# A change to a kernel

A Trainium2 kernel in Tile for eight cores. Each change is traced through the code before it is run; then its result is given, and at the end why.

## The inputs

From the reference program:

~~~python
kernel_name = 'mk_sandwich_d1_jaxref_r8_494994'
~~~

The reference program's inputs, by name, type and shape, before any split over the cores:

~~~text
L0_attn_x: bfloat16 [4, 1024, 128]
L0_attn_w_down_q: bfloat16 [64, 128]
L0_attn_w_down_kv: bfloat16 [64, 128]
L0_attn_w_up_q: bfloat16 [1024, 64]
L0_attn_w_up_k: bfloat16 [1024, 64]
L0_attn_w_up_v: bfloat16 [1024, 64]
L0_attn_w_out: bfloat16 [128, 1024]
L0_attn_ln_scale: bfloat16 [128]
L0_attn_ln_bias: bfloat16 [128]
L0_ffn_router_kernel_DE: bfloat16 [128, 8]
L0_ffn_kernel_gating_EDF: bfloat16 [8, 128, 256]
L0_ffn_kernel_up_EDF: bfloat16 [8, 128, 256]
L0_ffn_kernel_down_EFD: bfloat16 [8, 256, 128]
~~~

## The kernel

This version passes the check below.

~~~python
import numpy as np
from concourse import bass, mybir
dt = mybir.dt
F16, BF, F32 = dt.float16, dt.bfloat16, dt.float32
ACT = mybir.ActivationFunctionType
ALU = mybir.AluOpType
PSUM = bass.MemoryType.PSUM
EPS = 1e-5
NJ = 4
OWN_POS = [0, 1, 6, 7]
PAR_POS = [2, 3, 4, 5]
SEGS = [(256, 256), (0, 128), (128, 128), (512, 256), (768, 256)]
def input_shard_spec():
    return {"L0_attn_x": (("core_a", "core_b"), None, None)}
def _tables():
    inv = 1.0 / 10000.0 ** (np.arange(0, 64, 2, dtype=np.float32) / 64)
    fr = np.outer(np.arange(1024, dtype=np.float32), inv)
    cos = np.concatenate([np.cos(fr), np.cos(fr)], -1)[:, ::2].T
    sin = np.concatenate([np.sin(fr), np.sin(fr)], -1)[:, ::2].T
    C = np.concatenate([cos, cos, cos, cos], 0)
    S = np.concatenate([-sin, sin, -sin, sin], 0)
    tab = np.stack([C, S], 1)
    rope = np.zeros((2, 128, 2, 1024), np.float32)
    for half in range(2):
        for t in range(4):
            own = half * 512 + 4 * np.arange(128) + t
            par = (1 - half) * 512 + 4 * np.arange(128) + t
            rope[half, :, :, OWN_POS[t] * 128 : OWN_POS[t] * 128 + 128] = tab[:, :, own]
            rope[half, :, :, PAR_POS[t] * 128 : PAR_POS[t] * 128 + 128] = tab[:, :, par]
    perm = np.zeros((128, 256), np.float32)
    for h in range(2):
        for i in range(32):
            for two in range(2):
                row = h * 64 + 2 * i + two
                perm[row, h * 64 + two * 32 + i] = 1
                perm[row, 128 + h * 64 + (1 - two) * 32 + i] = 1
    cst = np.concatenate([np.eye(128, dtype=np.float32), perm], 1)
    return rope.astype(np.float16), cst.astype(np.float16)
def kernel(tc, ins, outs):
    nc = tc.nc
    pre = "L0_attn_"
    out = outs[0]
    rope_np, cst_np = _tables()
    rope_d = nc.inline_tensor(rope_np, name="rope_tab")
    cst_d = nc.inline_tensor(cst_np, name="cst_tab")
    x_d = ins[pre + "x"]
    import contextlib
    st = contextlib.ExitStack()
    with st:
        cp = st.enter_context(tc.tile_pool(name="const", bufs=1))
        wp = st.enter_context(tc.tile_pool(name="work", bufs=4))
        pS = st.enter_context(tc.tile_pool(name="pS", bufs=2, space=PSUM))
        pO = st.enter_context(tc.tile_pool(name="pO", bufs=1, space=PSUM))
        pM = st.enter_context(tc.tile_pool(name="pM", bufs=2, space=PSUM))
        pY = st.enter_context(tc.tile_pool(name="pY", bufs=1, space=PSUM))
        snd = [cp.tile([128, 2, 128], F16, name=f"snd{k}") for k in range(2)]
        rcv = [cp.tile([128, 8, 256], F16, name=f"rcv{k}") for k in range(2)]
        mine = cp.tile([128, 4, 128], BF, name="mine")
        PIECES = [(0, 1), (1, 1), (2, 2)]
        every = [cp.tile([128, 8, n * 128], BF, name=f"every{t}") for t, n in PIECES]
        cc = st.enter_context(
            tc.collective(
                replica_groups=[list(range(8))],
                shared_outs=[r[:] for r in rcv] + [e[:] for e in every],
                sems=5,
            )
        )
        st.enter_context(tc.manual_schedule())
        def mm(o, l, r, start=True, stop=True, **kw):
            return nc.tensor.matmul(o, l, r, start=start, stop=stop, **kw)
        def bank(tag="m", dtype=F32):
            if tag == "m":
                return pM.tile([128, 512 if dtype == F32 else 1024], dtype, name="bm", tag="m")
            return {"Y": Y, "pt": Y[:, 256:512].bitcast(F16), "ptb": Y[:, 256:512].bitcast(BF), "ao": Y[:, 128:256], "py": Y[:, 0:128]}[tag]
        Y = pY.tile([128, 512], F32, name="Y")
        held = set()
        def lock(name):
            while name in held:
                yield "hop"
            held.add(name)
        pid = nc.sync.partition_id()
        half = nc.sync.snap(pid & 1)
        ppid = nc.gpsimd.partition_id()
        ph = nc.gpsimd.snap(1 - (ppid & 1))
        pr = nc.s_assert_within(ppid >> 1, 0, 3)
        x_sb = cp.tile([128, 8, 128], BF, name="x_sb")
        cst = cp.tile([128, 384], F16, name="cst")
        rope = cp.tile([128, 2, 1024], F16, name="rope")
        xo = x_d[0, bass.ds(half * 512, 512), :].rearrange("(p t) d -> p t d", t=4)
        xp = x_d[0, bass.ds((1 - half) * 512, 512), :].rearrange("(p t) d -> p t d", t=4)
        nc.sync.dma_start(out=x_sb[:, 0:2, :], in_=xo[:, 0:2, :])
        nc.sync.dma_start(out=x_sb[:, 2:4, :], in_=xp[:, 0:2, :])
        epsh = cp.tile([128, 1], F32, name="epsh")
        nc.vector.memset(epsh[:], float(EPS * EPS / (1.0 + EPS)))
        dummy = cp.tile([128, 1], F32, name="dummy")
        nc.scalar.activation(dummy[:], epsh[:], ACT.Sqrt)
        wdn = cp.tile([128, 128], BF, name="wdn")
        nc.scalar.dma_start(out=cst[:], in_=cst_d[:, :])
        nc.scalar.dma_start(out=wdn[0:64, :], in_=ins[pre + "w_down_q"][:, :])
        nc.scalar.dma_start(out=wdn[64:128, :], in_=ins[pre + "w_down_kv"][:, :])
        sb2 = cp.tile([128, 2], BF, name="sb2")
        nc.scalar.dma_start(out=sb2[:, 0:1], in_=ins[pre + "ln_scale"][:].unsqueeze(1))
        nc.scalar.dma_start(out=sb2[:, 1:2], in_=ins[pre + "ln_bias"][:].unsqueeze(1))
        wqk = cp.tile([128, 4, 128], BF, name="wqk")
        phalf = nc.gpsimd.snap(ppid & 1)
        nc.gpsimd.dma_start(out=wqk[:, :, 0:64], in_=ins[pre + "w_up_q"][bass.ds(phalf * 512, 512), :].rearrange("(t p) c -> p t c", p=128))
        nc.gpsimd.dma_start(out=wqk[:, :, 64:128], in_=ins[pre + "w_up_k"][bass.ds(phalf * 512, 512), :].rearrange("(t p) c -> p t c", p=128))
        nc.sync.dma_start(out=x_sb[:, 4:6, :], in_=xp[:, 2:4, :])
        nc.sync.dma_start(out=x_sb[:, 6:8, :], in_=xo[:, 2:4, :])
        for a in range(2):
            nc.sync.dma_start(
                out=rope[:, :, 512 * a : 512 * a + 512],
                in_=rope_d[bass.ds(half, 1), :, :, 512 * a : 512 * a + 512].rearrange("o p a b -> p (o a) b"),
            )
        cka = cp.tile([128, 8, 65], F16, name="cka")
        ident = cst[:, 0:128]
        perm = cst[:, 128:384]
        identb = cp.tile([128, 128], BF, name="identb")
        nhalf = cp.tile([128, 4], F32, name="nhalf")
        wv = cp.tile([128, 4, 128], BF, name="wv")
        wT = [cp.tile([128, 4, 256], BF, name=f"wT{s}") for s in range(2)]
        kT = [cp.tile([128, 1024], F16, name=f"kT{j}") for j in range(NJ)]
        qT = [cp.tile([128, 4, 2, 256], F16, name=f"qT{j}") for j in range(NJ)]
        nc.vector.memset(wT[0][64:128], 0.0)
        nc.vector.memset(wT[1][0:64], 0.0)
        nc.gpsimd.memset(nhalf[:], -0.5)
        nc.gpsimd.memset(cka[:, :, 64:65], 1.0)
        for j in range(NJ):
            nc.gpsimd.memset(qT[j][64:128, :, 0, :], 0.0)
            nc.gpsimd.memset(qT[j][0:64, :, 1, :], 0.0)
        nc.gpsimd.memset(wv[:], 0.0)
        nc.gpsimd.tensor_copy(identb[:], ident)
        wdT = cp.tile([128, 128], F16, name="wdT")
        sbf = cp.tile([128, 2], F32, name="sbf")
        bet = cp.tile([128, 1], F32, name="bet")
        wdTu = cp.tile([128, 128], BF, name="wdTu")
        def down_weight():
            ps = bank("m")
            mm(ps[:, 0:128], wdn[:], ident)
            nc.scalar.copy(wdTu[:], ps[:, 0:128])
            nc.vector.tensor_copy(sbf[:], sb2[:])
            nc.vector.tensor_scalar(wdT[:], ps[:, 0:128], sbf[:, 0:1], float((1.0 + EPS) ** -0.5), ALU.mult, ALU.mult)
            mm(ps[:, 256:257], wdTu[:], sb2[:, 1:2])
            nc.vector.tensor_copy(bet[:], ps[:, 256:257])
        def up_weights(j2):
            ps = bank("m")
            for k in range(2):
                mm(ps[:, k * 256 : k * 256 + 256], wqk[:, 2 * j2 + k, :], perm)
            for s in range(2):
                r = slice(64 * s, 64 * s + 64)
                nc.scalar.copy(wT[s][r, 2 * j2 : 2 * j2 + 2, :].rearrange("p a b -> p (a b)"), ps[r, :])
        bsx = cp.tile([128, 8, 6], F32, name="bsx")
        mvx = cp.tile([128, 8, 2], F32, name="mvx")
        rh = cp.tile([128, 8], F32, name="rh")
        ry = cp.tile([128, 8], F32, name="ry")
        xn = cp.tile([128, 8, 128], F16, name="xn")
        xnT = cp.tile([128, 1024], F16, name="xnT")
        cT = cp.tile([128, 1024], F16, name="cT")
        def g_stats(g):
            for i in range(4 * g, 4 * g + 4):
                nc.vector.bn_stats(bsx[:, i, :], x_sb[:, i, :])
            for i in range(4 * g, 4 * g + 4):
                nc.vector.bn_aggr(mvx[:, i, :], bsx[:, i, :])
            s = slice(4 * g, 4 * g + 4)
            nc.scalar.activation(rh[:, s], mvx[:, s, 1], ACT.Sqrt, bias=epsh[:, 0:1])
            nc.vector.reciprocal(rh[:, s], rh[:, s])
        def g_norm(g):
            for i in range(4 * g, 4 * g + 4):
                nc.vector.tensor_scalar(xn[:, i, :], x_sb[:, i, :], mvx[:, i, 0:1], rh[:, i : i + 1], ALU.subtract, ALU.mult)
        def g_trans(g):
            pt = bank("pt")
            for i in range(4 * g, 4 * g + 4):
                nc.tensor.transpose(pt[:, (i % 4) * 128 : (i % 4) * 128 + 128], xn[:, i, :], ident)
            nc.scalar.copy(xnT[:, 512 * g : 512 * g + 512], pt)
        def g_lat(g):
            sl = slice(512 * g, 512 * g + 512)
            pc = bank("m")
            mm(pc[:], wdT[:], xnT[:, sl])
            nc.scalar.activation(cT[:, sl], pc[:], ACT.Identity, bias=bet[:, 0:1])
        def g_cka(g):
            pt = bank("pt")
            for i in range(4):
                c0 = 512 * g + i * 128
                nc.tensor.transpose(pt[:, i * 128 : i * 128 + 128], cT[:, c0 : c0 + 128], ident)
            nc.vector.tensor_copy(cka[:, 4 * g : 4 * g + 4, 0:64], pt[:, 0:512].rearrange("p (t c) -> p t c", t=4)[:, :, 64:128])
        ntag = [0]
        def unit(j, isk, u, eng=None, tags=("m", "m", "Y")):
            isk = int(isk)
            cs = slice(256 * u, 256 * u + 256)
            p = bank(tags[ntag[0] % len(tags)])
            ntag[0] += 1
            for s in range(2):
                mm(p[:, 256 * s : 256 * s + 256], wT[isk][:, j, 128 * s : 128 * s + 128], cT[:, cs])
            t = wp.tile([128, 2, 256], F16, name="rp", bufs=4)
            nc.vector.tensor_mul(t[:], p[:].rearrange("p (s c) -> p s c", s=2), rope[:, :, cs])
            e = eng or nc.gpsimd
            e2 = eng or nc.vector
            if isk:
                e.tensor_add(kT[j][:, cs], t[:, 0, :], t[:, 1, :])
            else:
                for h in range(2):
                    r = slice(64 * h, 64 * h + 64)
                    (e, e2)[h].tensor_add(qT[j][r, u, h, :], t[r, 0, :], t[r, 1, :])
        rl_all = cp.tile([128, 8, 8], F32, name="rl_all")
        blocks = []
        for si, (q0, C) in enumerate(SEGS):
            for j in range(NJ):
                nb = 4 if C == 256 else 2
                for b in range(nb):
                    blocks.append((si, q0, C, j, b, nb))
        Sb, Pb, Ob, Onb = {}, {}, {}, {}
        def QK(i):
            if i >= len(blocks):
                return
            si, q0, C, j, b, nb = blocks[i]
            S = Sb[i] = pS.tile([128, 1024], F32, name="S")
            nk = 512 // C
            u, o = q0 // 256, q0 % 256
            for kk in range(nk):
                kt = b * nk + kk
                mm(S[:, kk * 2 * C : kk * 2 * C + 2 * C], kT[j][:, kt * 128 : kt * 128 + 128], qT[j][:, u, :, o : o + C])
        def EXP(i):
            P = Pb[i] = wp.tile([128, 1024], BF, name="P")
            nc.scalar.activation(P[:], Sb.pop(i)[:], ACT.Exp, scale=0.125)
        def PV(i):
            si, q0, C, j, b, nb = blocks[i]
            nk, nq = 512 // C, C // 128
            P = Pb.pop(i)
            if b == 0:
                Ob[0] = pO.tile([128, 512], F32, name="O")
            Ov = Ob[0][:, 0 : 2 * nq * 66].rearrange("p (h t c) -> p h t c", h=2, t=nq)
            for kk in range(nk):
                kt = b * nk + kk
                for h in range(2):
                    for t in range(nq):
                        mm(
                            Ov[:, h, t, 0:65],
                            P[:, (2 * kk + h) * C + t * 128 : (2 * kk + h) * C + t * 128 + 128],
                            cka[:, kt, :],
                            start=(kt == 0 and h == 0 and t == 0),
                            stop=(kt == 7 and h == 1 and t == nq - 1),
                            skip_group_check=True,
                        )
            if b == nb - 1:
                if j == 0:
                    Onb[si] = wp.tile([128, nq, 512], F16, name="On", bufs=3)
                On = Onb[si]
                t0 = q0 // 128
                rl = rl_all[:, t0 : t0 + nq, 2 * j : 2 * j + 2].rearrange("p t h -> p h t")
                nc.vector.reciprocal(rl, Ov[:, :, :, 64])
                nc.vector.tensor_tensor(
                    On[:, :, j * 128 : j * 128 + 128].rearrange("p t (h c) -> p h t c", h=2),
                    Ov[:, :, :, 0:64],
                    rl.unsqueeze(3).to_broadcast([128, 2, nq, 64]),
                    ALU.mult,
                )
        wo = cp.tile([128, 512], BF, name="wo")
        M = cp.tile([128, 4, 128], F16, name="M")
        wr = cp.tile([128, 8], BF, name="wr")
        wg = cp.tile([128, 8, 256], BF, name="wg")
        wu = cp.tile([128, 8, 256], BF, name="wu")
        wdw = cp.tile([128, 8, 2, 128], BF, name="wdw")
        def late_loads():
            for t in (wo[0:1, 0:1], wr[0:1, 0:1], wg[0:1, 0, 0:1], wu[0:1, 0, 0:1], wdw[0:1, 0, 0, 0:1]):
                nc.vector.tensor_copy(t, cT[0:1, 1023:1024])
            nc.sync.dma_start(out=wo[:], in_=ins[pre + "w_out"][:, bass.ds(half * 512, 512)])
            wv_d = ins[pre + "w_up_v"][bass.ds(half * 512, 512), :].rearrange("(t h p) c -> h p t c", h=2, p=64)
            nc.sync.dma_start(out=wv[0:64, :, 0:64], in_=wv_d[0])
            nc.sync.dma_start(out=wv[64:128, :, 64:128], in_=wv_d[1])
            nc.sync.dma_start(out=wr[:], in_=ins["L0_ffn_router_kernel_DE"][:, :])
            nc.sync.dma_start(out=wg[:], in_=ins["L0_ffn_kernel_gating_EDF"][:, :, :].rearrange("e d f -> d e f"))
            nc.sync.dma_start(out=wu[:], in_=ins["L0_ffn_kernel_up_EDF"][:, :, :].rearrange("e d f -> d e f"))
            nc.sync.dma_start(out=wdw[:], in_=ins["L0_ffn_kernel_down_EFD"][:, :, :].rearrange("e (a p) d -> p e a d", p=128))
        y_sb = cp.tile([128, 4, 128], F32, name="y_sb")
        H = "hop"
        def build_M():
            for t in range(4):
                i = OWN_POS[t]
                nc.gpsimd.tensor_scalar(ry[:, t : t + 1], mvx[:, i, 1:2], EPS, None, ALU.add)
            nc.gpsimd.tensor_tensor(ry[:, 0:4], ry[:, 0:4], nhalf[:, 0:4], ALU.pow)
            woT = cp.tile([128, 4, 128], BF, name="woT")
            yield from lock("pt")
            for k in range(4):
                nc.tensor.transpose(bank("ptb")[:, k * 128 : k * 128 + 128], wo[:, k * 128 : k * 128 + 128], identb[:])
            yield H
            nc.vector.tensor_copy(woT[:].rearrange("p a b -> p (a b)"), bank("ptb"))
            held.discard("pt")
            yield H
            ps = bank("m")
            for k in range(4):
                mm(ps[:, k * 128 : k * 128 + 128], wv[:, k, :], woT[:, k, :])
            nc.vector.tensor_copy(M[:].rearrange("p a b -> p (a b)"), ps[:])
            for t in range(4):
                i = OWN_POS[t]
                nc.gpsimd.tensor_scalar(y_sb[:, t, :], x_sb[:, i, :], mvx[:, i, 0:1], ry[:, t : t + 1], ALU.subtract, ALU.mult)
        def out_proj(On, t):
            yield from lock("pt")
            pt = bank("pt")
            for j in range(NJ):
                nc.tensor.transpose(pt[:, j * 128 : j * 128 + 128], On[:, t, j * 128 : j * 128 + 128], ident)
            yield H
            OnT = wp.tile([128, 4, 128], F16, name="OnT")
            nc.vector.tensor_copy(OnT[:].rearrange("p a b -> p (a b)"), pt[:])
            held.discard("pt")
            yield H
            yield from lock("ao")
            ao_ps = bank("ao")
            for j in range(NJ):
                mm(ao_ps[:, 0:128], OnT[:, j, :], M[:, j, :], start=(j == 0), stop=(j == NJ - 1))
            yield H
        def send_partial(On, k):
            for t in range(2):
                yield from out_proj(On, t)
                nc.vector.tensor_copy(snd[k][:, t, :], bank("ao"))
                held.discard("ao")
                yield 200
            inc = cc.remote_dma_broadcast_einops(rcv[k][:], snd[k][:].rearrange("p t d -> p (t d)"), remote_sem=cc.sems[k], repeat="R p f -> S p R f")
            cc.wait_inc(cc.sems[k], inc, acquire=[rcv[k][:]])
        def add_partial(yr, t, n):
            r = rcv[t // 2][:].rearrange("p (a b) f -> p a b f", b=2)
            c = (t % 2) * 128
            rv = r[:, bass.ds(pr, 1), bass.ds(ph, 1), c : c + n * 128]
            y3 = y_sb[:, t : t + n, :].rearrange("p t d -> p (t d)")
            nc.gpsimd.tensor_add(yr[:].rearrange("p t d -> p (t d)").unsqueeze(1).unsqueeze(1), y3.unsqueeze(1).unsqueeze(1), rv)
        def publish(k):
            t, n = PIECES[k]
            sem = cc.sems[2 + k]
            inc = cc.remote_dma_broadcast_einops(every[k][:], mine[:, t : t + n, :].rearrange("p t d -> p (t d)"), remote_sem=sem, repeat="R p f -> S p R f")
            cc.wait_inc(sem, inc, acquire=[every[k][:]])
        def store(k):
            t, n = PIECES[k]
            ov = out[:, :, :].flatten_outer_dims().rearrange("(r p t) d -> p r t d", r=8, p=128)
            nc.sync.dma_start(out=ov[:, :, t : t + n, :], in_=every[k][:].rearrange("p r (t d) -> p r t d", t=n))
        def ln_rstd(src, res):
            bs = wp.tile([128, 6], F32, name="bs")
            mv = wp.tile([128, 2], F32, name="mv", bufs=8)
            r = wp.tile([128, 1], F32, name="r", bufs=8)
            nc.vector.bn_stats(bs[:], src)
            yield 200
            nc.vector.bn_aggr(mv[:], bs[:])
            yield 100
            nc.vector.tensor_scalar(r[:], mv[:, 1:2], EPS, None, ALU.add)
            nc.gpsimd.tensor_tensor(r[:], r[:], nhalf[:, 0:1], ALU.pow)
            res[:] = [mv[:, 0:1], r[:]]
            yield H
            yield H
        def tail(On, ti, t):
            yr = wp.tile([128, 1, 128], F32, name="yr")
            add_partial(yr, t, 1)
            yield from out_proj(On, ti)
            ao = wp.tile([128, 128], F32, name="ao")
            nc.vector.tensor_add(ao[:], bank("ao"), yr[:, 0, :])
            held.discard("ao")
            yield 200
            st_ = []
            yield from ln_rstd(ao[:], st_)
            x1 = wp.tile([128, 128], F32, name="x1")
            nc.vector.tensor_scalar(x1[:], ao[:], st_[0], st_[1], ALU.subtract, ALU.mult)
            yield 256
            nc.vector.tensor_add(x1[:], x1[:], x_sb[:, OWN_POS[t], :])
            yield 200
            yield from ln_rstd(x1[:], st_)
            th = wp.tile([128, 128], F16, name="th")
            nc.vector.tensor_scalar(th[:], x1[:], st_[0], st_[1], ALU.subtract, ALU.mult)
            yield H
            yield from lock("pt")
            pt = bank("pt")
            nc.tensor.transpose(pt[:, 0:128], th[:], ident)
            yield H
            tT = wp.tile([128, 128], F16, name="tT")
            nc.vector.tensor_copy(tT[:], pt[:, 0:128])
            held.discard("pt")
            yield H
            yield from lock("ao")
            mm(bank("ao")[:, 0:8], tT[:], wr[:])
            W = wp.tile([128, 8], F32, name="W")
            def router():
                yield H
                lg = wp.tile([128, 8], F32, name="lg")
                nc.vector.tensor_copy(lg[:], bank("ao")[:, 0:8])
                held.discard("ao")
                yield 70
                srt = wp.tile([128, 8], F32, name="srt")
                nc.vector.max(srt[:], lg[:])
                yield 70
                nm = wp.tile([128, 1], F32, name="nm")
                nc.vector.tensor_scalar(nm[:], srt[:, 0:1], -1.0, None, ALU.mult)
                yield H
                ex = wp.tile([128, 8], F32, name="ex")
                sm = wp.tile([128, 1], F32, name="sm")
                nc.scalar.activation(ex[:], srt[:], ACT.Exp, bias=nm[:, 0:1], accum_out=sm[:, 0:1])
                yield H
                d = wp.tile([128, 1], F32, name="d")
                nc.vector.reciprocal(sm[:], sm[:])
                yield 70
                nc.vector.scalar_tensor_tensor(d[:], ex[:, 1:2], -1.0, sm[:], ALU.add, ALU.mult)
                yield H
                tt = wp.tile([128, 1], F32, name="tt")
                nc.scalar.activation(tt[:], d[:], ACT.Tanh, scale=-0.5)
                yield H
                w2 = wp.tile([128, 2], F32, name="w2")
                W2 = wp.tile([128, 8], F32, name="W2")
                nc.vector.tensor_scalar(w2[:, 0:1], tt[:], -0.25, 0.25, ALU.mult, ALU.add)
                nc.vector.tensor_scalar(w2[:, 1:2], tt[:], 0.5, None, ALU.mult)
                yield 140
                nc.vector.tensor_scalar(W2[:], lg[:], srt[:, 1:2], w2[:, 0:1], ALU.is_ge, ALU.mult)
                nc.vector.tensor_scalar(W[:], lg[:], srt[:, 0:1], w2[:, 1:2], ALU.is_equal, ALU.mult)
                yield 140
                nc.vector.tensor_add(W[:], W[:], W2[:])
                yield H
                state["w"] = True
            state = {}
            bg.append(router())
            yield from lock("experts")
            acc = wp.tile([128, 128], F32, name="acc")
            pgu, tg, hh = {}, {}, {}
            for e in range(9):
                if e < 8:
                    p = pgu[e] = bank("m")
                    for f in range(2):
                        mm(p[:, f * 128 : f * 128 + 128], wg[:, e, f * 128 : f * 128 + 128], tT[:])
                    for f in range(2):
                        mm(p[:, 256 + f * 128 : 384 + f * 128], wu[:, e, f * 128 : f * 128 + 128], tT[:])
                    tg[e] = wp.tile([128, 256], F16, name="tg")
                    nc.scalar.activation(tg[e][:], p[:, 0:256], ACT.Tanh, scale=0.5)
                if e >= 1:
                    p, t_ = pgu.pop(e - 1), tg.pop(e - 1)
                    nc.vector.scalar_tensor_tensor(t_[:], t_[:], 1.0, p[:, 0:256], ALU.add, ALU.mult)
                    yield 330
                    hh[e - 1] = wp.tile([128, 256], F16, name="hh", bufs=9)
                    nc.vector.tensor_mul(hh[e - 1][:], t_[:], p[:, 256:512])
                    yield 330
                yield H
            while not state.get("w"):
                yield H
            pys = []
            acc1 = wp.tile([128, 128], F32, name="acc1")
            for a in range(3):
                if a < 2:
                    pys.append(bank("m"))
                    for n in range(4 * a, 4 * a + 4):
                        for f in range(2):
                            mm(pys[a][:, (n % 4) * 128 : (n % 4) * 128 + 128], hh[n][:, f * 128 : f * 128 + 128], wdw[:, n, f, :], start=(f == 0), stop=(f == 1))
                if a > 0:
                    for n in range(4 * a - 4, 4 * a):
                        py = pys[a - 1][:, (n % 4) * 128 : (n % 4) * 128 + 128]
                        ac = (acc, acc1)[n % 2]
                        if n < 2:
                            nc.vector.tensor_scalar(ac[:], py, W[:, n : n + 1], None, ALU.mult)
                        else:
                            nc.vector.scalar_tensor_tensor(ac[:], py, W[:, n : n + 1], ac[:], ALU.mult, ALU.add)
                        yield 263
                if a < 2:
                    yield H
            nc.vector.tensor_add(acc[:], acc[:], acc1[:])
            yield H
            held.discard("experts")
            yield from ln_rstd(acc[:], st_)
            nc.vector.tensor_scalar(acc[:], acc[:], st_[0], st_[1], ALU.subtract, ALU.mult)
            yield 256
            nc.vector.tensor_add(mine[:, t, :], acc[:], x1[:])
            publish(t)
        def last_tail(On):
            V = nc.vector
            yr = cp.tile([128, 2, 128], F32, name="yr2")
            add_partial(yr, 2, 2)
            nc.scalar.activation(dummy[:], epsh[:], ACT.Silu)
            OnT = []
            for t in range(2):
                pt = bank("m", F16)
                for j in range(NJ):
                    nc.tensor.transpose(pt[:, j * 128 : j * 128 + 128], On[:, t, j * 128 : j * 128 + 128], ident)
                o = wp.tile([128, 4, 128], F16, name="OnT")
                V.tensor_copy(o[:].rearrange("p a b -> p (a b)"), pt[:, 0:512])
                OnT.append(o)
            for t in range(2):
                for j in range(NJ):
                    mm(Y[:, t * 128 : t * 128 + 128], OnT[t][:, j, :], M[:, j, :], start=(j == 0), stop=(j == NJ - 1))
            ao = cp.tile([128, 2, 128], F32, name="ao2")
            V.tensor_add(ao[:].rearrange("p t d -> p (t d)"), Y[:, 0:256], yr[:].rearrange("p t d -> p (t d)"))
            def ln2(src, name):
                bs = cp.tile([128, 2, 6], F32, name=name + "b")
                mv = cp.tile([128, 2, 2], F32, name=name + "m")
                r = cp.tile([128, 2], F32, name=name + "r")
                for t in range(2):
                    V.bn_stats(bs[:, t, :], src[:, t, :])
                for t in range(2):
                    V.bn_aggr(mv[:, t, :], bs[:, t, :])
                V.tensor_scalar(r[:], mv[:, :, 1], EPS, None, ALU.add)
                nc.gpsimd.tensor_tensor(r[:], r[:], nhalf[:, 0:2], ALU.pow)
                return mv, r
            def norm2(dst, src, mr):
                mv, r = mr
                for t in range(2):
                    V.tensor_scalar(dst[:, t, :], src[:, t, :], mv[:, t, 0:1], r[:, t : t + 1], ALU.subtract, ALU.mult)
            x1 = cp.tile([128, 2, 128], F32, name="x12")
            norm2(x1, ao, ln2(ao, "l1"))
            V.tensor_add(x1[:], x1[:], x_sb[:, 6:8, :])
            th = cp.tile([128, 2, 128], F16, name="th2")
            norm2(th, x1, ln2(x1, "l2"))
            pt = bank("pt")
            for t in range(2):
                nc.tensor.transpose(pt[:, t * 128 : t * 128 + 128], th[:, t, :], ident)
            tT = cp.tile([128, 256], F16, name="tT2")
            V.tensor_copy(tT[:], pt[:, 0:256])
            pl = Y[:, 0:16]
            for t in range(2):
                mm(pl[:, 8 * t : 8 * t + 8], tT[:, t * 128 : t * 128 + 128], wr[:])
            sg, pu = {}, {}
            def gates(k):
                pg = pS.tile([128, 1024], F32, name="S")
                for e in (2 * k, 2 * k + 1):
                    for f in range(2):
                        c = (e % 2) * 512 + f * 256
                        mm(pg[:, c : c + 256], wg[:, e, f * 128 : f * 128 + 128], tT[:])
                sg[k] = wp.tile([128, 1024], F16, name="sg")
                nc.scalar.activation(sg[k][:], pg[:], ACT.Silu)
            def ups(e):
                p = pu[e] = bank("m")
                for f in range(2):
                    mm(p[:, f * 256 : f * 256 + 256], wu[:, e, f * 128 : f * 128 + 128], tT[:])
            lg = cp.tile([128, 2, 8], F32, name="lg2")
            srt = cp.tile([128, 2, 8], F32, name="srt2")
            ex = cp.tile([128, 2, 8], F32, name="ex2")
            dn = cp.tile([128, 2, 8], F32, name="dn2")
            sm = cp.tile([128, 2], F32, name="sm2")
            d = cp.tile([128, 2], F32, name="d2")
            tt = cp.tile([128, 2], F32, name="tt2")
            w2 = cp.tile([128, 2, 2], F32, name="w22")
            W = cp.tile([128, 2, 8], F32, name="W2")
            W2 = cp.tile([128, 2, 8], F32, name="W22")
            hh, py = {}, {}
            def mul(e):
                hh[e] = wp.tile([128, 512], F16, name="hh2", bufs=8)
                V.tensor_mul(hh[e][:], sg[e // 2][:, (e % 2) * 512 : (e % 2) * 512 + 512], pu[e][:])
            def down(e):
                if e % 2 == 0:
                    py["b"] = pO.tile([128, 512], F32, name="O") if e % 4 == 0 else Y
                p = py[e] = py["b"][:, (e % 2) * 256 : (e % 2) * 256 + 256]
                for t in range(2):
                    for f in range(2):
                        mm(p[:, t * 128 : t * 128 + 128], hh[e][:, f * 256 + t * 128 : f * 256 + t * 128 + 128], wdw[:, e, f, :], start=(f == 0), stop=(f == 1))
            acc = cp.tile([128, 2, 128], F32, name="acc2")
            def add(e):
                for t in range(2):
                    p = py[e][:, t * 128 : t * 128 + 128]
                    if e == 0:
                        V.tensor_scalar(acc[:, t, :], p, W[:, t, 0:1], None, ALU.mult)
                    else:
                        V.scalar_tensor_tensor(acc[:, t, :], p, W[:, t, e : e + 1], acc[:, t, :], ALU.mult, ALU.add)
            gates(0)
            V.tensor_copy(lg[:].rearrange("p t e -> p (t e)"), pl)
            for t in range(2):
                V.max(srt[:, t, :], lg[:, t, :])
            V.tensor_tensor(ex[:], srt[:], srt[:, :, 0:1].to_broadcast([128, 2, 8]), ALU.subtract)
            nc.scalar.activation(ex[:], ex[:], ACT.Tanh, scale=0.5)
            ups(0)
            ups(1)
            gates(1)
            mul(0)
            V.tensor_scalar(dn[:], ex[:], -1.0, 1.0, ALU.mult, ALU.add)
            ups(2)
            mul(1)
            V.reciprocal(dn[:], dn[:])
            ups(3)
            gates(2)
            mul(2)
            V.scalar_tensor_tensor(ex[:], ex[:], 1.0, dn[:], ALU.add, ALU.mult)
            ups(4)
            mul(3)
            V.reduce_sum(sm[:], ex[:], axis=mybir.AxisListType.X)
            ups(5)
            gates(3)
            V.reciprocal(sm[:], sm[:])
            down(0)
            V.scalar_tensor_tensor(d[:], ex[:, :, 1], -1.0, sm[:], ALU.add, ALU.mult)
            nc.scalar.activation(tt[:], d[:], ACT.Tanh, scale=-0.5)
            mul(4)
            down(1)
            ups(6)
            V.tensor_scalar(w2[:, :, 0], tt[:], -0.5, 0.5, ALU.mult, ALU.add)
            for t in range(2):
                V.tensor_scalar(W2[:, t, :], lg[:, t, :], srt[:, t, 1:2], w2[:, t, 0:1], ALU.is_ge, ALU.mult)
                V.tensor_scalar(W[:, t, :], lg[:, t, :], srt[:, t, 0:1], tt[:, t : t + 1], ALU.is_equal, ALU.mult)
            V.tensor_add(W[:], W[:], W2[:])
            mul(5)
            down(2)
            down(3)
            ups(7)
            add(0)
            mul(6)
            add(1)
            down(4)
            mul(7)
            down(5)
            add(2)
            add(3)
            down(6)
            add(4)
            down(7)
            add(5)
            add(6)
            add(7)
            norm2(acc, acc, ln2(acc, "l3"))
            V.tensor_add(mine[:, 2:4, :], acc[:], x1[:])
            publish(2)
        bg = []
        def run_bg(budget):
            live = list(bg)
            while live and budget > 0:
                for g in list(live):
                    try:
                        c = next(g)
                    except StopIteration:
                        bg.remove(g)
                        live.remove(g)
                        continue
                    if c == H:
                        live.remove(g)
                    else:
                        budget -= c
        g_stats(0)
        down_weight()
        g_norm(0)
        up_weights(0)
        g_trans(0)
        g_stats(1)
        g_norm(1)
        g_lat(0)
        unit(0, False, 1, nc.vector, tags=("m",))
        nc.scalar.activation(dummy[:], epsh[:], ACT.Exp)
        unit(0, True, 0, nc.vector, tags=("m",))
        g_trans(1)
        unit(0, True, 1, nc.vector, tags=("m",))
        QK(0)
        g_lat(1)
        g_cka(0)
        up_weights(1)
        unit(0, True, 2, nc.gpsimd, tags=("m",))
        unit(0, True, 3, nc.gpsimd, tags=("m",))
        late_loads()
        nblk = len(blocks)
        first_unit = {0: 1, 1: 0, 3: 2, 4: 3}
        LOOK = 5
        todo = []
        for i, (si, q0, C, j, b, nb) in enumerate(blocks):
            if b == 0 and si in first_unit and i > 0:
                todo.append((i, j, False, first_unit[si]))
            if si == 0 and i > 3:
                todo.append((i, j, True, b))
        for i in range(nblk + 1):
            if i < nblk:
                EXP(i)
                QK(i + 1)
            n = 0
            while todo and (todo[0][0] <= i + LOOK and n < 2 or i > 9 and n < 1):
                _, j, isk, u = todo.pop(0)
                unit(j, isk, u, tags=("m", "m", "Y") if i < 14 else ("m",))
                n += 1
            if i == 0:
                g_cka(1)
                continue
            if i == 16:
                bg.append(build_M())
            run_bg(1000)
            PV(i - 1)
            si, q0, C, j, b, nb = blocks[i - 1]
            if j == NJ - 1 and b == nb - 1:
                On = Onb[si]
                if si in (0, 3):
                    bg.append(send_partial(On, si // 3))
                elif si in (1, 2):
                    bg.append(tail(On, 0, si - 1))
        while bg:
            run_bg(100000)
        last_tail(Onb[4])
        for k in range(3):
            store(k)
~~~

## The check

Each version is built for the chip and then run in the instruction-level simulator with its race detector on. The run must end, and the outputs must be finite and agree with the reference within bounds. A version can fail by a data race, a semaphore race, a deadlock, NaN or inf, wrong values, a read of memory that it has not written, or a refusal by the build. The simulator fills memory that was never written with NaN and refuses most reads of bytes that still belong to an earlier tile. Tile gives a tile its slot at its first write; tiles of one tag take their slots in the order in which the code first writes them, while other ready work may be reordered; a deadlock over slots is found when the kernel is built.

## Change 1, to the kernel above

~~~diff
--- before.py
+++ after.py
@@ -191,7 +191,7 @@
             ntag[0] += 1
             for s in range(2):
                 mm(p[:, 256 * s : 256 * s + 256], wT[isk][:, j, 128 * s : 128 * s + 128], cT[:, cs])
-            t = wp.tile([128, 2, 256], F16, name="rp", bufs=4)
+            t = wp.tile([128, 2, 256], F16, name="rp", bufs=8)
             nc.vector.tensor_mul(t[:], p[:].rearrange("p (s c) -> p s c", s=2), rope[:, :, cs])
             e = eng or nc.gpsimd
             e2 = eng or nc.vector
@@ -274,22 +274,23 @@
         y_sb = cp.tile([128, 4, 128], F32, name="y_sb")
         H = "hop"
         def build_M():
+            woT = cp.tile([128, 4, 128], BF, name="woT")
+            yield from lock("pt")
+            for k in range(4):
+                nc.tensor.transpose(bank("ptb")[:, k * 128 : k * 128 + 128], wo[:, k * 128 : k * 128 + 128], identb[:])
+            yield H
+            nc.vector.tensor_copy(woT[:].rearrange("p a b -> p (a b)"), bank("ptb"))
+            held.discard("pt")
+            yield H
+            ps = bank("m")
+            for k in range(4):
+                mm(ps[:, k * 128 : k * 128 + 128], wv[:, k, :], woT[:, k, :])
+            nc.vector.tensor_copy(M[:].rearrange("p a b -> p (a b)"), ps[:])
+        def make_y():
             for t in range(4):
                 i = OWN_POS[t]
                 nc.gpsimd.tensor_scalar(ry[:, t : t + 1], mvx[:, i, 1:2], EPS, None, ALU.add)
             nc.gpsimd.tensor_tensor(ry[:, 0:4], ry[:, 0:4], nhalf[:, 0:4], ALU.pow)
-            woT = cp.tile([128, 4, 128], BF, name="woT")
-            yield from lock("pt")
-            for k in range(4):
-                nc.tensor.transpose(bank("ptb")[:, k * 128 : k * 128 + 128], wo[:, k * 128 : k * 128 + 128], identb[:])
-            yield H
-            nc.vector.tensor_copy(woT[:].rearrange("p a b -> p (a b)"), bank("ptb"))
-            held.discard("pt")
-            yield H
-            ps = bank("m")
-            for k in range(4):
-                mm(ps[:, k * 128 : k * 128 + 128], wv[:, k, :], woT[:, k, :])
-            nc.vector.tensor_copy(M[:].rearrange("p a b -> p (a b)"), ps[:])
             for t in range(4):
                 i = OWN_POS[t]
                 nc.gpsimd.tensor_scalar(y_sb[:, t, :], x_sb[:, i, :], mvx[:, i, 0:1], ry[:, t : t + 1], ALU.subtract, ALU.mult)
@@ -660,7 +661,9 @@
             if i == 0:
                 g_cka(1)
                 continue
-            if i == 16:
+            if i == 3:
+                make_y()
+            if i == 18:
                 bg.append(build_M())
             run_bg(1000)
             PV(i - 1)
~~~

### Trace

1. The hunks in order.
 - `unit`: tag `rp` of pool `work` goes from 4 to 8 slots; tile `[128, 2, 256]` F16, 1024 bytes per partition.
 - `build_M` now starts with `woT`, the `pt` lock, the transposes, and ends with the copy into `M`; it touches `Y[:, 256:512]` and one `m` bank.
 - The `ry` and `y_sb` lines move to a new plain function, `make_y`, on GpSimd; it touches `mvx`, `nhalf`, `x_sb`, `ry`, `y_sb`.
 - Main loop: `make_y()` at `i == 3`; `build_M` is appended at `i == 18` instead of 16.

2. `rp` slots: growth is 4 × 1024 = 4096 bytes. Does it fit? The `const` tiles come to about 88 KB (largest: `qT` 16384, `kT` 8192, `rcv` 8192, `every` 8192, expert weights 12288). The `work` tags come to about 60 KB (`P` 8192, `sg` 8192, `hh2` 8192, `On` 6144, and smaller ones). The total is near 155 KB, against roughly 208 KiB usable by the Trainium skill's SBUF page. Closed. More slots only remove waits between uses of `rp`.

3. `make_y` has no `yield`, so the call at `i == 3` emits its instructions at once. Are its inputs written? `mvx` comes from `g_stats(0)` and `g_stats(1)`, all eight indices, before the loop. `nc.gpsimd.memset(nhalf[:], -0.5)` is in the prologue. `x_sb` positions 0, 1, 6, 7 come from DMAs that `bn_stats` already consumes. All operands are SBUF, legal for GpSimd.

4. Does anything else use `ry` or `y_sb`? Only `add_partial` reads `y_sb`, in `tail` and `last_tail`, long after `i == 3`. The chain `ry` add, `ry` pow, `y_sb` is tracked through the tiles, and Tile places the semaphores. Closed.

5. Segment 0 has `C = 256`, so 4 × 4 = 16 blocks, indices 0 to 15. When does its sender start? At `i = 16`, `PV(i - 1)` handles block 15 with j = 3, b = 3, so `bg.append(send_partial(On, si // 3))` runs at the end of that trip. It is first advanced by `run_bg(1000)` at `i = 17`.

6. Before the change: `build_M` enters at 16 and takes `pt`. At 17 it copies `woT`, frees `pt`, and the sender transposes. At 18 `build_M` writes `M`, and the sender copies `OnT`. At 19 the sender reads `M`. The write is one trip ahead of the read.

7. After the change, by hand:
 - `i = 17`: `bg` holds only the sender. `held` is empty, so `lock("pt")` passes; four transposes of `On`; `yield H`.
 - `i = 18`: `bg` is [sender, build_M]. The sender copies `OnT`, does `held.discard("pt")`, yields H. `build_M` then takes `pt`, transposes `wo`, yields H.
 - `i = 19`: the sender passes `lock("ao")` (nobody holds it) and emits `mm(ao_ps[:, 0:128], OnT[:, j, :], M[:, j, :], ...)` for j = 0..3. `build_M` then copies `woT`, frees `pt`, yields H.
 - `i = 20`: the sender copies `ao` into `snd[0]`; `build_M` emits the `wv` matmuls and the copy into `M`.

8. Does another line write `M` before trip 19? `M = cp.tile(...)` only declares it; `late_loads` writes `wo`, `wv`, `wr`, `wg`, `wu`, `wdw`, not `M`. The sole writer is `nc.vector.tensor_copy(M[:]...)` in `build_M`. Could a dependency move the read later? The read is traced before its only write, so the pair is write-after-read, and the write would be held behind the read. The four matmuls therefore read bytes that nothing has written.

9. Does `pt` sharing break? In trip 18 the `ptb` transposes follow the copy of `pt` in traced order on the same tile `Y`, so they are ordered. `t = 1` of the sender reads `M` after its write at trip 20. No lock is left held, so no endless loop in `while bg`.

10. One fault, certain on every schedule: the first output projection of segment 0 reads `M` at trip 19, a trip before `M` is first written. NaN in `snd[0]` would only follow from that same read. The other moves close. The forecast is that the run stops at the read of never-written memory.

Verdict before the run: it reads memory that it has not written, or goes out of bounds (chance of passing: 3 in 100).

### Result

The version read memory that it had not written, or went out of bounds.

~~~text
concourse.bass_interp.WorkerFailure: Worker process crashed during simulation: 1 (exit code 1), 2 (exit code 1), 3 (exit code 1), 4 (exit code 1), 5 (exit code 1), 6 (exit code 1), 7 (exit code 1), 8 (exit code 1)
Worker 1 raised RuntimeError: Attempt to read data for sbuf tensor M_201 (id: 49) accessed memory that's uninitialized
(The other workers' errors are in this exception's `raised`, and on stderr.)
~~~

## Trying a fix

Steps 7 and 8 found this fault: sbuf tensor M_201 (id: 49) in Worker 1's message is likely the tile `M`, read at trip 19. The repair must start `build_M` at 16; at 17 the sender, appended earlier, would still take `pt` first.

~~~diff
--- before.py
+++ after.py
@@ -664,5 +664,5 @@
             if i == 3:
                 make_y()
-            if i == 18:
+            if i == 16:
                 bg.append(build_M())
             run_bg(1000)
~~~

`build_M` takes `pt` at 16, frees it at 17 before the sender runs, and writes `M` at 18; the sender first reads `M` at 19. The early `make_y` and eight `rp` slots stay. Remaining risk: a fault in the moved GpSimd chain, hidden by the stop. The chain's inputs are written in the prologue, so that risk is small. Chance of passing: 95 in 100.

The patched version passed the check.

The run confirms that starting `build_M` at 16 clears the refused read, and that the early `make_y` and eight `rp` slots pass beside it; neither was tested alone, and the patched version was not run on a chip. The patch cures the fault and gives up the delay to 18. "must start `build_M` at 16" is too strict: by the same count of trips a start at 14 or 15 would also write `M` in time, and a flag set after the write of `M` and awaited by the sender before its read would also order the two (neither was run).

## Why change 1 failed

The deciding rule comes from Tile's tracking of accesses in traced order: in straight code whose accesses Tile orders, a write traced after a read is only held behind it and can never feed it. Both generators take the `pt` lock, but it guards only the shared part of `Y`; no lock or flag makes the sender's read of `M` wait for the write in `build_M`. Before the change the trip count alone protected the read.

A chip would be harmed too: the first tile's `OnT` of segment 0 would be multiplied by leftover SBUF bytes and the product broadcast (not run).

The trace in hindsight. The forecast was right. Step 7 decided it by playing the trips, with step 5 fixing the sender's entry and step 8 the sole writer. The one loose figure is in step 2: "The total is near 155 KB", where its own parts, 88, 60 before the change and the growth of 4, add to 152; the space conclusion stands. The trips of steps 6, 7 and 9 recount correctly, and the second read, for t = 1, falls at 22. The result settles the question of step 8 whether a dependency could move the read later. No second fault was named, and none showed: the patched version keeps `make_y` and the `rp` slots and passes.

To carry over. When a change delays a background generator that fills a shared tile, or brings a reader of that tile forward, count the trips of the writer and of its earliest reader hop by hop, since a dependency tracked in trace order cannot place a later-traced write before the read.
